# A change to a kernel

A Trainium2 kernel in raw Bass. Each change is traced through the code before it is run; then its result is given, and at the end why.

## The inputs

From the reference program:

~~~python
kernel_name = 'mk_xattn_ffn_d4_seqx_r4_ba49c8'
~~~

The reference program's inputs, by name, type and shape:

~~~text
x: float32 [2, 1024, 256]
ctx_1024: float32 [2, 77, 256]
L0_xattn_Wq: float32 [256, 1024]
L0_xattn_Wkv: float32 [256, 2048]
L0_xattn_Wo: float32 [1024, 256]
L0_xattn_ln1_w: float32 [256]
L0_xattn_ln1_b: float32 [256]
L0_xattn_ln2_w: float32 [256]
L0_xattn_ln2_b: float32 [256]
L0_ffn_Wg: float32 [256, 8]
L0_ffn_bg: float32 [8]
L0_ffn_W1: float32 [8, 256, 256]
L0_ffn_b1: float32 [8, 256]
L0_ffn_W2: float32 [8, 256, 256]
L0_ffn_b2: float32 [8, 256]
L1_xattn_Wq: float32 [256, 256]
L1_xattn_bq: float32 [256]
L1_xattn_Wkv: float32 [512, 256]
L1_xattn_bkv: float32 [512]
L1_xattn_Wo: float32 [256, 256]
L1_xattn_bo: float32 [256]
L1_ffn_router_w: float32 [8, 256]
L1_ffn_router_b: float32 [8]
L1_ffn_temperature: float32 [1]
L1_ffn_wg: float32 [8, 256, 512]
L1_ffn_wp: float32 [8, 256, 512]
L1_ffn_wo: float32 [8, 512, 256]
L2_xattn_wq: float32 [256, 256]
L2_xattn_bq: float32 [256]
L2_xattn_wk: float32 [256, 256]
L2_xattn_bk: float32 [256]
L2_xattn_wv: float32 [256, 256]
L2_xattn_bv: float32 [256]
L2_xattn_wo: float32 [256, 256]
L2_xattn_bo: float32 [256]
L2_ffn_ln1_w: float32 [256]
L2_ffn_ln2_w: float32 [256]
L2_ffn_wq: float32 [256, 256]
L2_ffn_wk: float32 [256, 256]
L2_ffn_wv: float32 [256, 256]
L2_ffn_wo: float32 [256, 256]
L2_ffn_gate_w: float32 [8, 256]
L2_ffn_w1: float32 [8, 512, 256]
L2_ffn_w2: float32 [8, 256, 512]
L2_ffn_w3: float32 [8, 512, 256]
L3_ffn_phi: float32 [256, 64, 32]
L3_ffn_W: float32 [64, 256, 256]
L3_ffn_b: float32 [64, 256]
~~~

## The kernel

This version passes the check below. Parts that the changes do not touch are left out, as marked.

~~~python
from contextlib import ExitStack
import concourse.bass as bass
from concourse import mybir
ALU = mybir.AluOpType
ACT = mybir.ActivationFunctionType
F32 = mybir.dt.float32
F32R = mybir.dt.float32r
U32 = mybir.dt.uint32
AX = mybir.AxisListType
P = 128
B = 2
S = 1024
T = B * S
D = 256
C = D // P
CTX = 77
BLK = 512
NBLK = T // BLK
TILES = T // P
EPS = 1e-5
# ... lines 21 to 27 left out
def zero_rows(engine, cells, zeros, zeroed):
    flat = cells.rearrange("(p r) d -> p (r d)", p=P)
    run = max(n for n in range(1, BLK + 1) if flat.shape[1] % n == 0)
    cells = flat.rearrange("p (k n) -> p k n", n=run)
    engine.dma_start(cells, zeros[:, 0:run].unsqueeze(1).broadcast_to(list(cells.shape))).then_inc(zeroed, 16)
class Scope:
    def __init__(self, nc, stack, stage):
        self.nc, self.stack, self.stage = nc, stack, stage
        self.semaphores = []
        stack.callback(self.clear)
    def clear(self):
        for s in self.semaphores:
            self.nc.gpsimd.sem_clear(s)
    def sb(self, name, shape, dt=F32):
        return self.stack.enter_context(self.nc.sbuf_tensor(f"{self.stage}_{name}", shape, dt))
    def psum(self, name="banks"):
        return self.stack.enter_context(self.nc.psum_tensor(f"{self.stage}_{name}", [P, 8, BLK], F32))
    def sem(self, name):
        self.semaphores.append(self.stack.enter_context(self.nc.semaphore(f"{self.stage}_{name}")))
        return self.semaphores[-1]
def load_stage(nc, stage, pairs):
    with ExitStack() as stack:
        loaded = Scope(nc, stack, stage).sem("loaded")
        with nc.Block() as block:
            @block.sync
            def _(sp):
# ... lines 54 to 74 stand in the diff
                @block.sync
                def _(sp):
                    for dst, src, loaded in early:
                        sp.dma_start(dst, src).then_inc(loaded, 16)
# ... lines 79 to 90 stand in the diff
                    if n + AHEAD < len(jobs) and not rms:
                        mean(n + AHEAD)
                    if n < 0:
# ... lines 94 to 161 stand in the diff
    PIECE = KEYS // 3
    PW = PIECE + 1
    KT = S // P + 1
    QT = S // P
    UNITS = 2 * QT
    RING = 3
    assert PIECE * 3 == KEYS and PIECE % 2
    OWN = [slice(0, DH), slice(DH, P)]
    OTHER = [slice(DH, P), slice(0, DH)]
    AUX = [DH, 0]
    MAX_BANKS = (3, 6, 7)
    DEN_BANKS = (3, 6)
    PIECES = 3 * UNITS
    with ExitStack() as stack:
        sc = Scope(nc, stack, "A")
        wqkv = sc.sb("wqkv", [P, 3, C, P])
        wo = sc.sb("wo", [P, D])
        q_one = sc.sb("q_one", [P, 2, 2, S], F32R)
        q_two = sc.sb("q_two", [P, 2, 2, S], F32R)
# ... lines 181 to 199 stand in the diff
        def units(engine, body, prologue=None):
            if prologue:
                prologue(0, 0)
            for b in range(B):
                body(b, b, b == 0, False)
            with engine.Fori(1, HP - 1) as hp:
# ... lines 206 to 210 left out
        def _(sp):
            def load_in(pair):
                sp.dma_start(wqkv[:, :, :, :], w_qkv[pair].rearrange("o p t c n -> p (o t) c n")).then_inc(s["in_loaded"], 16)
            def load_out(pair):
                sp.dma_start(wo[:, :], w_o[pair].rearrange("o p n -> p (o n)")).then_inc(s["out_loaded"], 16)
            def send_rows(m, b):
                sp.wait_ge(s["rows_ready"], m + 1)
                for j in range(2):
                    sp.dma_start(q_two[AUX[j]:AUX[j] + 1, b, j, :].bitcast(F32).rearrange("o (t n) -> o t n", n=P),
                                 nmax_rows[j * QT:(j + 1) * QT, :].bitcast(F32)).then_inc(s["row_ready"], 16)
            def pair_of_units(hp, pair, following):
                if pair is not None:
                    sp.wait_ge(s["y_ps"], 4 * hp)
                    load_out(pair)
                if following is not None:
                    sp.wait_ge(s["v_ps"], 2 * hp + 2)
                    load_in(following)
# ... lines 228 to 241 stand in the diff
        def _(pe):
            def project(operand, b):
                for blk in range(2):
                    for c in range(C):
                        mm = pe.matmul(ps[:, 6 + blk, :], wqkv[:, operand, c, :],
                                       a[:, c, b * S + blk * BLK:b * S + (blk + 1) * BLK], start=c == 0, stop=c == C - 1)
                return mm
            def project_q(m, b):
                if b == 0:
                    pe.wait_ge(s["in_loaded"], 8 * m + 16)
                wait(pe, s["logden_ready"], 2 * m - 2)
                project(0, b).then_inc(s["q_ps"], 1)
            def project_k(m, b):
                if isinstance(m, int) and m < 2:
                    pe.wait_ge(s["q_lo"], 2 * m + 2)
# ... lines 257 to 376 left out
            def leave_last(n):
                pe.wait_ge(s["heads_ready"], n + 1)
                for c in range(C):
                    if c:
                        pe.wait_ge(s["x_added"], 2 * n + 1)
                    for blk in range(2):
# ... lines 383 to 389 stand in the diff
            def q_hi(m, b):
                act.wait_ge(s["q_ps"], m + 1)
                for j in range(2):
                    act.activation(q_one[OWN[j], b, j, :], bank_pair(6)[OWN[j]], ACT.Copy).then_inc(s["q_hi"], 1)
            def k_hi(m, b):
                act.wait_ge(s["k_ps"], m + 1)
                for j in range(2):
                    act.activation(k_one[OWN[j], b, j, 0:S], bank_pair(6)[OWN[j]], ACT.Copy).then_inc(s["k_hi"], 1)
            def ctx_copy(m, b):
                act.wait_ge(s["ctx_ps"], m + 1)
                for j in range(2):
                    act.activation(k_one[OWN[j], b, j, S:KEYS], ps[OWN[j], 3, 0:CTX], ACT.Copy).then_inc(s["ctx_hi"], 1)
                act.activation(v_tok[0:CTX, b, KT - 1, :], ps[0:CTX, 3, P:2 * P], ACT.Copy).then_inc(s["ctx_v"], 1)
            def v_copy(m, b):
                act.wait_ge(s["v_ps"], m + 1)
                act.activation(v_tok[:, b, 0:KT - 1, :], ps[:, 6:8, :].rearrange("p b (t n) -> p (b t) n", n=P),
                               ACT.Copy).then_inc(s["v_ready"], 1)
# ... lines 407 to 411 left out
            def body(n, b, first, last):
                m, mb = n + 1, 1 - b
                for kt in range(KT):
                    kw = P if kt < KT - 1 else CTX
                    for j in range(2):
# ... lines 417 to 419 left out
                        for blk in range(2):
                            half = 4 * kt + 2 * j + blk
                            act.wait_ge(s["score_ps"], 4 * KT * n + half + 1)
                            act.activation(probs[0:kw, j, kt % RING, blk * BLK:(blk + 1) * BLK], ps[0:kw, half % 3, :],
                                           ACT.Exp, scale=1.0 / 8.0).then_inc(s["exp_ready"], 1)
                        if last:
                            continue
                        if (kt, j) == (0, 0):
                            q_hi(m, mb)
                        if (kt, j) == (2, 0):
                            k_hi(m, mb)
                            ctx_copy(m, mb)
                        if (kt, j) == (2, 1):
                            v_copy(m, mb)
                act.wait_ge(s["den_ps"], n + 1)
                for blk in range(2):
                    act.activation(logden[:, blk * BLK:(blk + 1) * BLK], ps[:, DEN_BANKS[blk], :],
# ... lines 437 to 443 stand in the diff
            def split_q(m, b):
                for j in range(2):
                    dve.wait_ge(s["q_hi"], 2 * m + j + 1)
                    dve.tensor_tensor(q_two[OWN[j], b, j, :], bank_pair(6)[OWN[j]], q_one[OWN[j], b, j, :].bitcast(F32),
                                      ALU.subtract).then_inc(s["q_lo"], 1)
            def repeat_q(m, b):
                for j in range(2):
                    dve.tensor_copy(q_one[OTHER[j], b, j, :], q_one[OWN[j], b, j, :].bitcast(F32)).then_inc(s["q_dup"], 1)
            def prepare_k(m, b):
                for j in range(2):
                    dve.wait_ge(s["k_hi"], 2 * m + j + 1)
                    dve.tensor_tensor(k_one[OTHER[j], b, j, 0:S], bank_pair(6)[OWN[j]], k_one[OWN[j], b, j, 0:S].bitcast(F32),
                                      ALU.subtract).then_inc(s["k_lo"], 1)
                dve.wait_ge(s["ctx_v"], m + 1)
                for j in range(2):
                    dve.wait_ge(s["ctx_hi"], 2 * m + j + 1)
# ... lines 460 to 472 left out
            def add(n, b, c):
                dve.wait_ge(s["y_ps"], 2 * n + c + 1)
                part = x[:, c, b * S:(b + 1) * S]
                dve.tensor_tensor(part, part, bank_pair(6), ALU.add).then_inc(s["x_added"], 1)
            def body(n, b, first, last):
# ... lines 478 to 487 left out
                dve.tensor_tensor(heads[:, :], bank_pair(4), rden[:, :], ALU.mult).then_inc(s["heads_ready"], 1)
                if last:
                    for c in range(C):
                        add(n, b, c)
                    dve.wait_ge(s["x_added"], 2 * n + 2)
            def prologue(m, b):
# ... lines 494 to 506 stand in the diff
            def body(n, b, first, last):
                for kt in range(1, KT):
                    kw = P if kt < KT - 1 else CTX
                    for j in range(2):
                        pool.wait_ge(s["exp_ready"], 4 * KT * n + 4 * kt + 2 * j + 2)
                        if kt == 1:
                            before = probs[:, j, 0, :]
                            wait(pool, s["den_ps"], n)
                        else:
                            before = key_sums[0:kw, j, :]
# ... lines 517 to 520 left out
def chain(engine, sem):
# ... lines 522 to 527 left out
def top_experts(dve, step, order, score, left, index, keep, firsts, onehots, tops):
    wide = [P, TILES, E]
    for k, hot in enumerate(onehots):
        src = left if k else score
# ... lines 532 to 541 left out
def moe(nc, name, kind, func, hidden, pairs, consts, x, y, t, plus, norm):
    K = 1 if kind == "top1" else 2
    KT = K * TILES
# ... lines 545 to 567 left out
    with ExitStack() as stack:
        sc = Scope(nc, stack, name)
# ... lines 570 to 574 left out
        small = [(router_w[:, :, :], t[f"{name}_router_w"]), (order[:, :], t["c_order"]), (tri[:, :], t["c_before"]),
                 (token_c[:, :], t["c_token"]), (slot_c[:, :, :], t["c_slot"][:, 0:SLOTS * H].rearrange("p (i h) -> p i h", h=H)),
                 (steps_c[:, :], t["c_slots"][:, 0:MOST]), (tiles_c[:, :], t["c_tiles"][:, 0:SLOTS]), (part_c[:, :], t["c_part"])]
        bias = temperature = None
        if f"{name}_router_b" in t:
            bias_t = sc.sb("router_b", [P, E])
            small.append((bias_t[:, :], t[f"{name}_router_b"]))
            bias = bias_t[:, :]
# ... lines 583 to 586 left out
        small_loaded = sc.sem("small_loaded")
        norm([(dst, src, small_loaded) for dst, src in small])
# ... lines 589 to 617 left out
        ps = sc.psum()
# ... lines 619 to 637 left out
        block = stack.enter_context(nc.Block())
# ... lines 639 to 650 left out
        def _(sp):
            def load(i):
# ... lines 653 to 740 left out
                                          tile_in[:, i % LOADS, h, c * P:(c + 1) * P], consts["ident"][:, :])
# ... lines 742 to 795 left out
        def _(dve):
# ... lines 797 to 861 left out
            count, tiles, ends, shift, base = (per_e[:, k, :] for k in range(5))
# ... lines 863 to 938 left out
            def leave(i):
# ... lines 940 to 943 left out
                if biased:
                    extra = raw[:, i % RAWS, W_IN + W_OUT + MC:ROW].unsqueeze(1).broadcast_to([P, H, D])
                    left = dve.tensor_tensor(z[:, i % ZS], bank, extra, ALU.add)
                else:
                    left = dve.tensor_tensor(z[:, i % ZS], bank, route[:, i, :, 1:2].broadcast_to([P, H, D]), ALU.mult)
# ... lines 949 to 969 left out
            def add(g):
                dve.wait_ge(s["back_ps"], g + 1)
                part = x[:, :, g * BLK:(g + 1) * BLK]
# ... lines 973 to 1041 left out
def context_attention(nc, name, consts, x, y, ctx, t):
    DH = 16
    GROUPS = 4
    RG = P // GROUPS
    PAIR = 2 * CTX
    STEPS = NBLK * C * 2
    TB = BLK // P
    RING = 3
    with ExitStack() as stack:
        sc = Scope(nc, stack, name)
        w = {k: sc.sb(k, [P, C, D]) for k in ("wk", "wv", "wq", "wo")}
        bias = {k: sc.sb(k, [P, C]) for k in ("bk", "bq", "bv", "bo")}
        half, mark, ones = sc.sb("half", [P, 2]), sc.sb("mark", [P, 2 * C]), sc.sb("ones", [CTX, 2, RG])
        loaded = sc.sem("loaded")
        loads = [(w["wk"][:, :, :], t[f"{name}_wk"]), (bias["bk"][:, :], t[f"{name}_bk"]), (half[:, :], t["c_half"]),
# ... lines 1057 to 1064 left out
        v_tok = sc.sb("v_tok", [CTX, B, 2, C * GROUPS, RG])
        nmax = sc.sb("nmax", [P, TB, GROUPS, RG])
        nmax_rows = sc.sb("nmax_rows", [P, 2, BLK], F32R)
        probs = sc.sb("probs", [CTX, RING, GROUPS, BLK])
# ... lines 1069 to 1071 left out
        ps = sc.psum()
# ... lines 1073 to 1075 left out
        block = stack.enter_context(nc.Block())
# ... lines 1077 to 1295 left out
        def _(pool):
            pool.memset(v_tok[:, :, :, :, :], 0.0).then_inc(s["zeroed"], 1)
            pool.memset(nmax[:, :, :, :], 0.0).then_inc(s["zeroed"], 1)
def self_attention(nc, consts, h, r, t):
    GROUPS, NH, DH = 4, 4, 16
    HR = P // 2
    KT = S // P
    QB = S // BLK
    STEPS = QB * KT
    RING = 3
    AUX = 32
    V0 = 32
    PIECES = NH * KT * QB
    den, y_out, both, spread, value, piece, now, rows = "den", "y", "both", "spread", "value", "piece", "now", "rows"
# ... lines 1310 to 1328 left out
    for i, jobs in others.items():
# ... lines 1330 to 1332 left out
    NEXT = [[job for job in jobs if job[0] in AHEAD or job == (rows, 0)] for jobs in schedule]
    NOW = [[job for job in jobs if job[0] == now or job == (rows, 1)] for jobs in schedule]
    NN, NW, NL = (sum(map(len, plan)) for plan in (NEXT, NOW, [LEAVING]))
# ... lines 1336 to 1346 left out
        shift = 0 if plan is NEXT else NN
        return 4 + (shift + place) % 3
    with ExitStack() as stack:
        sc = Scope(nc, stack, "F1")
        w_in = sc.sb("w_in", [P, 2, C, P])
        w_out = sc.sb("w_out", [P, D])
        k_one = sc.sb("k_one", [P, 1])
# ... lines 1354 to 1360 left out
        v_tok = sc.sb("v_tok", [P, B, KT, P])
        probs = sc.sb("probs", [P, RING, NH, BLK])
        part_max = sc.sb("part_max", [P, NH * KT, QB])
# ... lines 1364 to 1370 left out
        ps = sc.psum()
# ... lines 1372 to 1374 left out
        block = stack.enter_context(nc.Block())
# ... lines 1376 to 1397 left out
            def load_in(g):
                sp.dma_start(w_in[:, :, :, :], t["F1_w_in"][g].rearrange("o p t c n -> p (o t) c n")).then_inc(s["in_loaded"], 16)
            def load_out(g):
                sp.dma_start(w_out[:, :], t["F1_w_out"][g].rearrange("o p n -> p (o n)")).then_inc(s["out_loaded"], 16)
# ... lines 1402 to 1432 left out
        def _(pe):
            def fill(kind, i, m, mb, left, base, place, plan=None):
# ... lines 1435 to 1453 left out
                elif kind == value:
                    for at, kt in enumerate(VALUES[i]):
                        t0 = mb * S + kt * P
# ... lines 1457 to 1530 left out
        def _(act):
# ... lines 1532 to 1540 left out
            def body(n, b, first, last):
                base, plan = first_job(n, first), jobs_of(first, last)
                for i, jobs in enumerate(plan):
                    if i >= RING:
                        act.wait_ge(s["pv_ps"], STEPS * n + i - RING + 1)
                    for pair in range(NH // 2):
                        heads_at = slice(2 * pair, 2 * pair + 2)
                        act.wait_ge(s["score_ps"], NH * STEPS * n + NH * i + 2 * pair + 2)
                        act.activation(probs[:, i % RING, heads_at, :], ps[:, heads_at, :], ACT.Exp,
                                       scale=DH ** -0.5).then_inc(s["exp_ready"], 1)
# ... lines 1551 to 1562 left out
        def _(dve):
# ... lines 1564 to 1566 left out
            def empty(kind, i, m, mb, left, base, place, plan):
# ... lines 1568 to 1579 left out
                elif kind == y_out:
                    c, blk = divmod(i, QB)
                    part = h[:, c, mb * S + blk * BLK:mb * S + (blk + 1) * BLK]
# ... lines 1583 to 1635 left out
def align_stage(nc, consts, x, y, ctx, t):
# ... lines 1637 to 1652 left out
    with ExitStack() as whole:
# ... lines 1654 to 1657 left out
        with ExitStack() as stack:
# ... lines 1659 to 1661 left out
            norm = sc.sb("norm", [CTX, B])
# ... lines 1663 to 1670 left out
            def _(pool):
                pool.memset(fill[:, :], BIG).then_inc(s["filled"], 1)
                for c in range(C):
                    pool.tensor_tensor(ctx_sq[:, c, :], ctx[:, c, :], ctx[:, c, :], ALU.mult).then_inc(s["ctx_squared"], 1)
                pool.memset(total[:, :, :], BIG).then_inc(s["wave_filled"], 1)
                pool.memset(cost_wave[:, :, :], BIG).then_inc(s["wave_filled"], 1)
            @block.scalar
            def _(act):
                for n in range(NBLK):
                    act.activation(y_sq[:, :, n * BLK:(n + 1) * BLK], y[:, :, n * BLK:(n + 1) * BLK], ACT.Square)\
                       .then_inc(s["y_squared"], 1)
                for n in range(NBLK):
                    act.wait_ge(s["dist_ready"], n + 1)
                    act.activation(cost[:, n * BLK:(n + 1) * BLK], dist[:, n % 2, :], ACT.Sqrt).then_inc(s["cost_ready"], 1)
# ... lines 1685 to 1738 left out
        with ExitStack() as stack:
# ... lines 1740 to 1747 left out
            ctx_hi, ctx_lo = sc.sb("ctx_hi", [CTX, B, D], F32R), sc.sb("ctx_lo", [CTX, B, D], F32R)
# ... lines 1749 to 1759 left out
            def _(pool):
                pool.memset(path[:, :, :], 0.0).then_inc(s["path_zeroed"], 1)
                pool.memset(move[:, 0, SLOTS, :], 1.0).then_inc(s["move_zeroed"], 1)
                pool.memset(move[:, 1, SLOTS, :], 0.0).then_inc(s["move_zeroed"], 1)
                pool.memset(left[:, SLOTS, :], 0.0).then_inc(s["move_zeroed"], 1)
            @block.sync
            def _(sp):
                sp.dma_start(ctx_rows[:, :, :], t["G_ctx_rows"]).then_inc(s["ctx_loaded"], 16)
                sp.wait_ge(s["path_zeroed"], 1)
                sp.dma_start(path[:, SLOTS, :], t["G_end"]).then_inc(s["end_loaded"], 16)
                for first, last in ((LATE, SLOTS), (0, LATE)):
                    sp.wait_ge(s["path_ready"], SLOTS - first)
                    for b in range(B):
                        sp.dma_start(skewed(path_dram, b, first, last), path[32 * b:32 * b + CK, first:last, 0:W])\
                          .then_inc(path_stored[b], 16)
                for b in range(B):
                    sp.wait_ge(path_stored[b], 32)
                    sp.dma_start(path_rows[:, b, :].bitcast(F32), straight(path_dram, b)).then_inc(path_loaded[b], 16)
            @block.scalar
            def _(act):
                act.wait_ge(s["ctx_loaded"], 16)
                act.activation(ctx_hi[:, :, :], ctx_rows[:, :, :], ACT.Copy).then_inc(s["hi_ready"], 1)
            @block.vector
            def _(dve):
# ... lines 1784 to 1826 left out
                for n in range(NBLK):
                    dve.wait_ge(s["out_ps"], n + 1)
                    part = x[:, :, n * BLK:(n + 1) * BLK]
# ... lines 1830 to 1832 left out
            def _(pe):
                pe.wait_ge(s["lo_ready"], 1)
                for n in range(NBLK):
                    b, blk = divmod(n, S // BLK)
                    if blk == 0:
                        pe.wait_ge(path_loaded[b], 16)
                    for c in range(C):
                        for k, part in enumerate((ctx_hi, ctx_lo)):
                            mm = pe.matmul(ps[:, C * n + c, :], part[:, b, c * P:(c + 1) * P],
                                           path_rows[:, b, blk * BLK:(blk + 1) * BLK], start=k == 0, stop=k == 1)
                    mm.then_inc(s["out_ps"], 1)
def slots_stage(nc, consts, x, y, t, phi, phi_loaded, out):
    N, PS = 64, 32
    SL = N * PS
    Q = SL // BLK
    TB = S // P
# ... lines 1849 to 1852 left out
    with ExitStack() as outer:
# ... lines 1854 to 1859 left out
        RING = 3
        staged = mc.sb("staged", [P, B, C, BLK])
        part_max, nmax = mc.sb("part_max", [P, B, TB, Q]), mc.sb("nmax", [P, TILES])
# ... lines 1863 to 1868 left out
        with ExitStack() as stack:
# ... lines 1870 to 1880 left out
            def _(sp):
                def store(q):
                    sp.wait_ge(s["staged_ready"], B * (q + 1))
                    for b in range(B):
                        sp.dma_start(slots_dram[b][:, :, q * BLK:(q + 1) * BLK], staged[:, b]).then_inc(s["stored"], 16)
                for q in range(2, Q):
                    sp.wait_ge(s["logits_ps"], TB * (q - 1))
                    sp.dma_start(phi[:, q % 2], t["H_phi"][q]).then_inc(phi_loaded[q % 2], 16)
                    store(q - 2)
                store(Q - 2)
                sp.wait_ge(s["stored"], 16 * B * (Q - 1))
                sp.dma_start(w[0], t["H_w"][order[0]]).then_inc(w_loaded[0], 16)
# ... lines 1893 to 1901 left out
                                              y[:, c, tile * P:(tile + 1) * P], consts["ident"][:, :])
# ... lines 1903 to 1932 left out
            def _(act):
                for n, (q, m) in enumerate(steps):
                    act.wait_ge(s["logits_ps"], n + 1)
                    act.activation(logits[:, m, q * BLK:(q + 1) * BLK], ps[:, 2 * (n % 2), :], ACT.Copy).then_inc(s["kept0"], 1)
                    act.wait_ge(s["diff_ready"], n + 1)
                    if n >= 2:
                        act.wait_ge(s["slots_ps"], n - 1)
                    for b in range(B):
                        act.activation(dispatch[:, n % 2, b, :], diff[:, n % 2, :], ACT.Sigmoid,
                                       scale=1.0 - 2.0 * b).then_inc(s["dispatch_ready"], 1)
# ... lines 1943 to 1974 left out
            def _(pool):
                for n, (q, m) in enumerate(steps):
                    pool.wait_ge(s["kept0"], n + 1)
                    pool.wait_ge(s["kept1"], n + 1)
                    if n >= 2:
                        pool.wait_ge(s["dispatch_ready"], B * (n - 1))
                    cols = slice(q * BLK, (q + 1) * BLK)
                    pool.tensor_tensor(diff[:, n % 2, :], logits[:, m, cols], logits[:, TB + m, cols],
                                       ALU.subtract).then_inc(s["diff_ready"], 1)
        with ExitStack() as stack:
            sc = Scope(nc, stack, "H2")
            w.append(sc.sb("w", [P, GE, C, D]))
            bias = sc.sb("bias", [P, RING, D])
# ... lines 1988 to 1995 left out
            def group(b, g):
                return slots[b][:, :, g * P:(g + 1) * P]
            @block.sync
            def _(sp):
                def load(i):
# ... lines 2001 to 2060 left out
            def _(act):
                def exp(n):
                    act.activation(logits[:, n, :], logits[:, n, :], ACT.Exp, bias=nmax[:, n:n + 1],
                                   accum_out=total[:, n:n + 1]).then_inc(s["exp_ready"], 1)
                exp(0)
                exp(1)
                for g in range(G):
                    if g + 2 < G:
                        exp(g + 2)
                    act.wait_ge(s["turned_ps"], g + 1)
                    act.activation(logits[:, g, 0:SL // 2], ps[:, 4:6, :].rearrange("p b n -> p (b n)"), ACT.Copy)\
                       .then_inc(s["turned_a"], 1)
                act.wait_ge(s["turned_a"], G)
        middle.close()
        with ExitStack() as stack:
            sc = Scope(nc, stack, "H3")
            RING = 4
# ... lines 2078 to 2085 left out
            def group(b, g):
# ... lines 2087 to 2090 left out
            def split(n, low):
                return share[:, n % RING, low, :].rearrange("p (t k) -> p t k", t=BT)
            @block.sync
            def _(sp):
                for blk in range(NBLK):
                    sp.wait_ge(s["x_added"], blk + 1)
                    cells = (slice(None), slice(None), slice(blk * BLK, (blk + 1) * BLK))
                    sp.dma_start(out[cells], x[cells]).then_inc(s["stored"], 16)
                sp.wait_ge(s["stored"], 16 * NBLK)
            @block.scalar
            def _(act):
                for n, (b, g, half) in enumerate(parts):
                    m = n // HALVES
                    if half == 0:
                        if n >= RING:
                            act.wait_ge(s["used"], n - RING + HALVES)
                        act.activation(made[:, m % (RING // 2), 0], group(b, g), ACT.Copy).then_inc(s["made_hi"], 1)
                    if n >= RING:
                        act.wait_ge(s["used"], n - RING + 1)
                    act.activation(split(n, 0), part_of(b, g, half), ACT.Copy).then_inc(s["share_hi"], 1)
            @block.vector
            def _(dve):
                def add(b):
                    dve.wait_ge(s["used"], HALVES * G * (b + 1))
                    for half in range(HALVES):
                        blk = b * HALVES + half
                        part = x[:, :, blk * BLK:(blk + 1) * BLK]
# ... lines 2118 to 2131 left out
            def _(pe):
                for n, (b, g, half) in enumerate(parts):
                    m = n // HALVES
                    pe.wait_ge(s["made_lo"], m + 1)
                    pe.wait_ge(s["share_lo"], n + 1)
                    for c in range(C):
                        bank = ps[:, C * (b * HALVES + half) + c, :]
                        hi, lo = (made[:, m % (RING // 2), low, c, :] for low in range(2))
                        pe.matmul(bank, hi, share[:, n % RING, 0, :], start=g == 0, stop=False)
                        pe.matmul(bank, hi, share[:, n % RING, 1, :], start=False, stop=False)
                        mm = pe.matmul(bank, lo, share[:, n % RING, 0, :], start=False, stop=g == G - 1)
                    mm.then_inc(s["used"], 1)
def program(nc, t, out):
    t = dict(t)
    for name, K in MOE_CHOICES.items():
        t[f"scratch_{name}_in"] = nc.dram_tensor(f"moe_in_{name}", [slots_of(K) * SLOT, D + ROUTE[K]], F32).ap()
        t[f"scratch_{name}_out"] = nc.dram_tensor(f"moe_out_{name}", [K * T + slots_of(K) * SLOT, D], F32).ap()
    with ExitStack() as stack:
        sc = Scope(nc, stack, "g")
        x = sc.sb("x", [P, C, T])
        y = sc.sb("y", [P, C, T])
        ctx = sc.sb("ctx", [P, C, B * CTX])
        t["soft_raw_loaded"] = [sc.sem(f"raw_loaded{n}") for n in range(3)]
        t["soft_scattered"] = sc.sem("scattered")
        t["soft_z_stored"] = [sc.sem(f"z_stored{n}") for n in range(3)]
# ... lines 2157 to 2197 stand in the diff
        norm_stage(nc, "nG", consts, norm_jobs(x, y))
        align_stage(nc, consts, x, y, ctx, t)
        with ExitStack() as layer:
            ls = Scope(nc, layer, "H0")
            phi = ls.sb("phi", [P, 2, C, BLK])
            phi_loaded = [ls.sem(f"phi_loaded{n}") for n in range(2)]
            norm_stage(nc, "nH", consts, norm_jobs(x, y), early=[(phi[:, n], t["H_phi"][n], phi_loaded[n]) for n in range(2)])
            slots_stage(nc, consts, x, y, t, phi, phi_loaded, out)
def lay_out(np, i):
# ... lines 2207 to 2210 left out
    def router(w):
        return np.pad(rows(w), ((0, 0), (0, 0), (0, P // NBLK - E)))
    def column(v):
        return v.reshape(-1, P).T
    def everywhere(v):
        return np.broadcast_to(v, (P,) + v.shape)
    def experts(name, w_in, w_out, *biases):
        w = np.stack(w_in, axis=1)
        parts = [w.reshape(E, len(w_in), C, P, -1).transpose(0, 3, 1, 2, 4), w_out.reshape(E, -1, P, D).transpose(0, 2, 1, 3),
                 *biases]
# ... lines 2221 to 2227 stand in the diff
         "c_token": np.arange(T, dtype=np.float32).reshape(TILES, P).T,
         "c_slot": np.arange(SLOTS_MAX * SLOT, dtype=np.float32).reshape(-1, P).T,
         "c_order": everywhere(np.arange(E, 0, -1, dtype=np.float32))}
    for k in ("ln1_w", "ln1_b", "ln2_w", "ln2_b"):
        t["L0_xattn_" + k] = column(i["L0_xattn_" + k])
    wq, wkv = i["L0_xattn_Wq"], i["L0_xattn_Wkv"]
    stacked = np.stack([wq, wkv[:, :1024], wkv[:, 1024:]])
    t["A_wqkv"] = stacked.reshape(3, C, P, 8, P).transpose(3, 2, 0, 1, 4)
    t["A_wo"] = i["L0_xattn_Wo"].reshape(8, P, D)
# ... lines 2237 to 2260 left out
    wo = np.zeros((4, 4, 32, D), np.float32)
# ... lines 2262 to 2276 left out
    k_one = np.zeros((2, 64, 1), np.float32)
# ... lines 2278 to 2306 left out
~~~

## The check

Each version is built for the chip and then run in the instruction-level simulator with its race detector on. The run must end, and the outputs must be finite and agree with the reference within bounds. A version can fail by a data race, a semaphore race, a deadlock, NaN or inf, wrong values, a read of memory that it has not written, or a refusal by the build. The simulator fills memory that was never written with NaN and refuses most reads of bytes that still belong to an earlier tile. The race detector takes semaphore waits and drains, with what follows from them, as order. Queue order serves between TensorE's matmuls and transposes, except in the row-tile case below; on another engine it does not order a compute instruction's write after an earlier compute instruction's read, whatever the distance. It also counts as data races, when nothing orders them, two engines on one PSUM bank and 32-partition quadrant, reads included; two matmuls from different row tiles of one tiling mode into one bank and quadrant; and two Pool instructions in which different Q7 cores both read or both write the same 16 partitions, the cores being counted from each operand's start partition. A wait on an engine's compute instruction covers its earlier compute instructions. Most reads of SBUF or PSUM bytes last written under another tensor's name are refused, padding included.

## Change 1, to the kernel above

~~~diff
--- before.py
+++ after.py
@@ -54,21 +54,25 @@
                 for dst, src in pairs:
                     sp.dma_start(dst, src).then_inc(loaded, 16)
                 sp.wait_ge(loaded, 16 * len(pairs))
-def norm_stage(nc, stage, consts, jobs, rms=False, early=()):
-    GROUP = 4
-    groups = [range(n, min(n + GROUP, len(jobs))) for n in range(0, len(jobs), GROUP)]
+def norm_stage(nc, stage, consts, jobs, rms=False, early=(), arrivals=None, small=None, meanwhile=None):
+    GROUP = 5
+    assert len(jobs) <= GROUP
     with ExitStack() as stack:
         sc = Scope(nc, stack, stage)
         squared = sc.sb("squared", [P, GROUP, C, BLK])
         logvar = sc.sb("logvar", [P, GROUP, BLK])
         rstd = sc.sb("rstd", [P, GROUP, BLK])
+        again = [n for n, job in enumerate(jobs) if job[6] is not None]
+        logvar2, rstd2 = (sc.sb(n, [P, GROUP, BLK]) if again else None for n in ("logvar2", "rstd2"))
+        first_log = sc.sb("first_log", [P, 1])
         ps = sc.psum()
         mean_ready, centred_ready, squared_ready = sc.sem("mean_ready"), sc.sem("centred_ready"), sc.sem("squared_ready")
         var_ready, log_ready, rstd_ready = sc.sem("var_ready"), sc.sem("log_ready"), sc.sem("rstd_ready")
-        normed, scaled = sc.sem("normed"), sc.sem("scaled")
-        affine = [n for n, job in enumerate(jobs) if job[4] is not None]
+        log2_ready, rstd2_ready, scaled = sc.sem("log2_ready"), sc.sem("rstd2_ready"), sc.sem("scaled")
+        normed, shifted = sc.sem("normed"), sc.sem("shifted")
+        eps, twice_eps = consts["eps"][:, 0:1], consts["eps"][:, 1:2]
         def centred(n):
-            src, dst, t0, w, _, _ = jobs[n]
+            src, dst, t0, w = jobs[n][:4]
             return (src if rms else dst)[:, :, t0:t0 + w]
         with nc.Block() as block:
             if early:
@@ -79,12 +83,11 @@
             @block.tensor
             def _(pe):
                 def mean(n):
-                    src, _, t0, w, _, _ = jobs[n]
-                    if n >= GROUP:
-                        pe.wait_ge(centred_ready, n - GROUP + 1)
+                    src, _, t0, w = jobs[n][:4]
+                    for semaphore, value in arrivals[n] if arrivals else []:
+                        pe.wait_ge(semaphore, value)
                     for c in range(C):
-                        mm = pe.matmul(ps[:, n % GROUP, 0:w], consts["mean"][:, :], src[:, c, t0:t0 + w],
-                                       start=c == 0, stop=c == C - 1)
+                        mm = pe.matmul(ps[:, n, 0:w], consts["mean"][:, :], src[:, c, t0:t0 + w], start=c == 0, stop=c == C - 1)
                     mm.then_inc(mean_ready, 1)
                 AHEAD = 2
                 for n in range(-AHEAD, len(jobs)):
@@ -94,68 +97,75 @@
                         continue
                     w = jobs[n][3]
                     pe.wait_ge(squared_ready, n + 1)
-                    if n >= GROUP:
-                        pe.wait_ge(log_ready, n - GROUP + 1)
                     for c in range(C):
-                        mm = pe.matmul(ps[:, GROUP + n % GROUP, 0:w], consts["mean"][:, :], squared[:, n % GROUP, c, 0:w],
-                                       start=c == 0, stop=c == C - 1)
+                        mm = pe.matmul(ps[:, n, 0:w], consts["mean"][:, :], squared[:, n, c, 0:w], start=c == 0, stop=c == C - 1)
                     mm.then_inc(var_ready, 1)
             @block.vector
             def _(dve):
-                for group in groups:
-                    for n in group if not rms else []:
-                        src, dst, t0, w, _, _ = jobs[n]
-                        dve.wait_ge(mean_ready, n + 1)
-                        dve.tensor_tensor(centred(n), src[:, :, t0:t0 + w],
-                                          ps[:, n % GROUP, 0:w].unsqueeze(1).broadcast_to([P, C, w]),
-                                          ALU.subtract).then_inc(centred_ready, 1)
-                    for n in group:
-                        _, dst, t0, w, _, _ = jobs[n]
-                        dve.wait_ge(rstd_ready, n + 1)
+                if small:
+                    dve.wait_ge(*small)
+                for n in range(len(jobs)) if not rms else []:
+                    src, dst, t0, w = jobs[n][:4]
+                    dve.wait_ge(mean_ready, n + 1)
+                    dve.tensor_tensor(centred(n), src[:, :, t0:t0 + w], ps[:, n, 0:w].unsqueeze(1).broadcast_to([P, C, w]),
+                                      ALU.subtract).then_inc(centred_ready, 1)
+                for n, (_, dst, t0, w, scale, _, also) in enumerate(jobs):
+                    if also is not None:
+                        dst2, scale2 = also
+                        dve.wait_ge(rstd2_ready, n + 1)
+                        for c in range(C):
+                            dve.scalar_tensor_tensor(out=dst2[:, c, t0:t0 + w], in0=centred(n)[:, c], scalar=scale2[:, c:c + 1],
+                                                     in1=rstd2[:, n, 0:w], op0=ALU.mult, op1=ALU.mult).then_inc(scaled, 1)
+                        dve.wait_ge(scaled, C * (n + 1))
+                    dve.wait_ge(rstd_ready, n + 1)
+                    if scale is None:
                         dve.tensor_tensor(dst[:, :, t0:t0 + w], centred(n),
-                                          rstd[:, n % GROUP, 0:w].unsqueeze(1).broadcast_to([P, C, w]),
-                                          ALU.mult).then_inc(normed, 1)
+                                          rstd[:, n, 0:w].unsqueeze(1).broadcast_to([P, C, w]), ALU.mult).then_inc(normed, C)
+                        continue
+                    for c in range(C):
+                        dve.scalar_tensor_tensor(out=dst[:, c, t0:t0 + w], in0=centred(n)[:, c], scalar=scale[:, c:c + 1],
+                                                 in1=rstd[:, n, 0:w], op0=ALU.mult, op1=ALU.mult).then_inc(normed, 1)
             @block.scalar
             def _(act):
-                for group in groups:
-                    for n in group:
-                        if not rms:
-                            act.wait_ge(centred_ready, n + 1)
-                        if n >= GROUP:
-                            act.wait_ge(var_ready, n - GROUP + 1)
-                        act.activation(squared[:, n % GROUP, :, 0:jobs[n][3]], centred(n), ACT.Square).then_inc(squared_ready, 1)
-                    for n in group:
-                        w = jobs[n][3]
-                        act.wait_ge(var_ready, n + 1)
-                        act.activation(logvar[:, n % GROUP, 0:w], ps[:, GROUP + n % GROUP, 0:w], ACT.Ln,
-                                       bias=consts["eps"][:, 0:1]).then_inc(log_ready, 1)
-                    for n in group:
-                        w = jobs[n][3]
-                        act.wait_ge(log_ready, n + 1)
-                        if n >= GROUP:
-                            act.wait_ge(normed, n - GROUP + 1)
-                        act.activation(rstd[:, n % GROUP, 0:w], logvar[:, n % GROUP, 0:w], ACT.Exp,
-                                       scale=-0.5).then_inc(rstd_ready, 1)
-            if affine:
+                if small:
+                    act.wait_ge(*small)
+                act.activation(first_log[:, :], eps, ACT.Ln)
+                for n in range(len(jobs)):
+                    if not rms:
+                        act.wait_ge(centred_ready, n + 1)
+                    act.activation(squared[:, n, :, 0:jobs[n][3]], centred(n), ACT.Square).then_inc(squared_ready, 1)
+                for n, job in enumerate(jobs):
+                    w, twice = job[3], job[5] is not None and job[5][1]
+                    act.wait_ge(var_ready, n + 1)
+                    if n in again:
+                        act.activation(logvar2[:, n, 0:w], ps[:, n, 0:w], ACT.Ln, bias=twice_eps,
+                                       scale=1.0 + EPS).then_inc(log2_ready, 1)
+                    if twice:
+                        act.activation(logvar[:, n, 0:w], ps[:, n, 0:w], ACT.Ln, bias=twice_eps, scale=1.0 + EPS).then_inc(log_ready, 1)
+                    else:
+                        act.activation(logvar[:, n, 0:w], ps[:, n, 0:w], ACT.Ln, bias=eps).then_inc(log_ready, 1)
+                for n, job in enumerate(jobs):
+                    w = job[3]
+                    if n in again:
+                        act.wait_ge(log2_ready, n + 1)
+                        act.activation(rstd2[:, n, 0:w], logvar2[:, n, 0:w], ACT.Exp, scale=-0.5).then_inc(rstd2_ready, 1)
+                    act.wait_ge(log_ready, n + 1)
+                    act.activation(rstd[:, n, 0:w], logvar[:, n, 0:w], ACT.Exp, scale=-0.5).then_inc(rstd_ready, 1)
+                for n, (_, dst, t0, w, _, shift, _) in enumerate(jobs):
+                    for c in range(C) if shift is not None else []:
+                        act.wait_ge(normed, C * n + c + 1)
+                        act.activation(dst[:, c, t0:t0 + w], dst[:, c, t0:t0 + w], ACT.Identity,
+                                       bias=shift[0][:, c:c + 1]).then_inc(shifted, 1)
+            if meanwhile:
                 @block.gpsimd
                 def _(pool):
-                    for n in affine:
-                        _, dst, t0, w, scale, shift = jobs[n]
-                        pool.wait_ge(normed, n + 1)
-                        for c in range(C):
-                            part = dst[:, c, t0:t0 + w]
-                            if shift is None:
-                                pool.tensor_scalar(part, part, scale[:, c:c + 1], None, ALU.mult).then_inc(scaled, 1)
-                            else:
-                                pool.tensor_scalar(part, part, scale[:, c:c + 1], shift[:, c:c + 1],
-                                                   ALU.mult, ALU.add).then_inc(scaled, 1)
-                    pool.wait_ge(scaled, C * len(affine))
-def norm_jobs(src, dst, scale=None, shift=None):
-    return [(src, dst, n * BLK, BLK, scale, shift) for n in range(NBLK)]
+                    meanwhile(pool)
+def norm_jobs(src, dst, scale=None, shift=None, twice=False, also=None):
+    return [(src, dst, n * BLK, BLK, scale, None if shift is None else (shift, twice), also) for n in range(NBLK)]
 def wait(engine, semaphore, value):
     if not isinstance(value, int) or value > 0:
         engine.wait_ge(semaphore, value)
-def latent_attention(nc, consts, x, a, ctx_n, w_qkv, w_o, t, zeros, slots_zeroed):
+def latent_attention(nc, consts, x, a, ctx_n, w_qkv, w_o, t, zeros, slots_zeroed, norm):
     HP = 8
     DH = 64
     KEYS = S + CTX
@@ -181,19 +191,33 @@
         k_one = sc.sb("k_one", [P, 2, 2, KEYS + 1], F32R)
         k_two = sc.sb("k_two", [P, 2, 2, KEYS + 1], F32R)
         v_tok = sc.sb("v_tok", [P, 2, KT, P])
-        probs = sc.sb("probs", [P, 2, RING, S])
-        key_sums = sc.sb("key_sums", [P, 2, S])
         part_max = sc.sb("part_max", [P, UNITS, 3])
         nmax = sc.sb("nmax", [P, UNITS])
         nmax_rows = sc.sb("nmax_rows", [UNITS, P], F32R)
+        zeroed, ones_set, in_loaded, out_loaded = (sc.sem(n) for n in "zeroed ones_set in_loaded out_loaded".split())
+        def clear(pool):
+            pool.memset(zeros[:, :], 0.0)
+            for buf in (k_two, q_two, k_one):
+                pool.memset(buf[:, :, :, :].bitcast(F32), 0.0).then_inc(zeroed, 1)
+            pool.wait_ge(zeroed, 3)
+            for j in range(2):
+                pool.memset(k_two[AUX[j]:AUX[j] + 1, :, j, :].bitcast(F32), 1.0).then_inc(ones_set, 1)
+            pool.wait_ge(ones_set, 2)
+            pool.memset(v_tok[:, :, :, :], 0.0)
+            pool.memset(part_max[:, :, :], 0.0)
+        norm([(wqkv[:, :, :, :], w_qkv[slice(0, 1)].rearrange("o p t c n -> p (o t) c n"), in_loaded),
+              (wo[:, :], w_o[slice(0, 1)].rearrange("o p n -> p (o n)"), out_loaded)], clear)
+        probs = sc.sb("probs", [P, 2, RING, S])
+        key_sums = sc.sb("key_sums", [P, 2, S])
         logden = sc.sb("logden", [P, S])
         rden = sc.sb("rden", [P, S])
         heads = sc.sb("heads", [P, S])
         ps = sc.psum()
-        names = """zeroed in_loaded out_loaded q_ps q_hi q_dup q_lo k_ps k_hi k_lo v_ps v_ready ctx_ps ctx_hi ctx_lo ctx_v
+        names = """q_ps q_hi q_dup q_lo k_ps k_hi k_lo v_ps v_ready ctx_ps ctx_hi ctx_lo ctx_v
                    k_second piece_ps piece_max nmax_ready rows_ps rows_ready row_ready score_ps exp_ready
                    pv_ps summed den_ps logden_ready rden_ready heads_ready y_ps x_added"""
         s = {n: sc.sem(n) for n in names.split()}
+        s["in_loaded"], s["out_loaded"] = in_loaded, out_loaded
         def bank_pair(b):
             return ps[:, b:b + 2, :].rearrange("p b n -> p (b n)")
         block = stack.enter_context(nc.Block())
@@ -228,14 +252,13 @@
                 send_rows(2 * hp + 1, 1)
                 if following is not None:
                     send_rows(2 * hp + 2, 0)
-            load_in(slice(0, 1))
-            load_out(slice(0, 1))
             send_rows(0, 0)
             pair_of_units(0, None, slice(1, 2))
             zero_rows(sp, t["scratch_D_in"], zeros, slots_zeroed)
             with sp.Fori(1, HP - 1) as hp:
                 pair_of_units(hp, bass.ds(hp, 1), bass.ds(hp + 1, 1))
             pair_of_units(HP - 1, slice(HP - 1, HP), None)
+            zero_rows(sp, t["scratch_B_in"], zeros, slots_zeroed)
             zero_rows(sp, t["scratch_F_in"], zeros, slots_zeroed)
             sp.wait_ge(slots_zeroed, 16 * len(MOE_CHOICES))
         @block.tensor
@@ -383,7 +406,6 @@
                         mm = pe.matmul(ps[:, 6 + blk, :], wo[:, c * P:(c + 1) * P], heads[:, blk * BLK:(blk + 1) * BLK],
                                        start=True, stop=True)
                     mm.then_inc(s["y_ps"], 1)
-            pe.wait_ge(s["zeroed"], 7)
             units(pe, body, prologue)
         @block.scalar
         def _(act):
@@ -437,7 +459,6 @@
                                    ACT.Ln).then_inc(s["logden_ready"], 1)
                 act.wait_ge(s["logden_ready"], 2 * n + 2)
                 act.activation(rden[:, :], logden[:, :], ACT.Exp, scale=-1.0).then_inc(s["rden_ready"], 1)
-            act.wait_ge(s["zeroed"], 7)
             units(act, body, prologue)
         @block.vector
         def _(dve):
@@ -494,13 +515,6 @@
                 split_q(m, b)
                 repeat_q(m, b)
                 prepare_k(m, b)
-            for buf in (q_two, k_one, k_two, v_tok):
-                dve.memset(buf[:, :, :, :] if buf is v_tok else buf[:, :, :, :].bitcast(F32), 0.0).then_inc(s["zeroed"], 1)
-            dve.wait_ge(s["zeroed"], 4)
-            for j in range(2):
-                dve.memset(k_two[AUX[j]:AUX[j] + 1, :, j, :].bitcast(F32), 1.0).then_inc(s["zeroed"], 1)
-            dve.memset(part_max[:, :, :], 0.0).then_inc(s["zeroed"], 1)
-            dve.wait_ge(s["zeroed"], 7)
             units(dve, body, prologue)
         @block.gpsimd
         def _(pool):
@@ -2157,41 +2171,41 @@
         t["soft_fetches"], t["soft_scatters"], t["soft_stores"] = [0, 0, 0], [0], [0, 0, 0]
         names = ["mean", "ident", "ones"]
         consts = {n: sc.sb(n, [P, P]) for n in names}
-        consts["eps"] = sc.sb("eps", [P, 1])
-        load_stage(nc, "load", [(x[:, :, :], t["x"]), (ctx[:, :, :], t["ctx"]), (consts["eps"][:, :], t["c_eps"])]
-                   + [(consts[n][:, :], t["c_" + n]) for n in names])
+        consts["eps"] = sc.sb("eps", [P, 2])
         with ExitStack() as layer:
             ls = Scope(nc, layer, "A0")
             ctx_n = ls.sb("ctx_n", [P, C, B * CTX])
             lnw = {k: ls.sb(k, [P, C]) for k in ("ln1_w", "ln1_b", "ln2_w", "ln2_b")}
-            load_stage(nc, "loadA", [(v[:, :], t["L0_xattn_" + k]) for k, v in lnw.items()])
             zeros = ls.sb("zeros", [P, BLK])
-            zeros_ready, slots_zeroed = ls.sem("zeros_ready"), ls.sem("slots_zeroed")
-            with nc.Block() as block:
-                @block.vector
-                def _(dve):
-                    dve.memset(zeros[:, :], 0.0).then_inc(zeros_ready, 1)
-                @block.scalar
-                def _(act):
-                    act.wait_ge(zeros_ready, 1)
-                    zero_rows(act, t["scratch_B_in"], zeros, slots_zeroed)
-            norm_stage(nc, "nA1", consts, norm_jobs(x, y))
-            norm_stage(nc, "nA2", consts, norm_jobs(y, y, scale=lnw["ln2_w"], shift=lnw["ln2_b"])
-                       + [(ctx, ctx_n, 0, B * CTX, lnw["ln1_w"], lnw["ln1_b"])])
-            latent_attention(nc, consts, x, y, ctx_n, t["A_wqkv"], t["A_wo"], t, zeros, slots_zeroed)
+            slots_zeroed, small_loaded, ctx_loaded = ls.sem("slots_zeroed"), ls.sem("small_loaded"), ls.sem("ctx_loaded")
+            x_loaded = [ls.sem(f"x_loaded{n}") for n in range(NBLK)]
+            def x_block(n):
+                return slice(None), slice(None), slice(n * BLK, (n + 1) * BLK)
+            small = [(consts["mean"][:, :], t["c_mean"]), (consts["eps"][:, :], t["c_eps"])] \
+                + [(v[:, :], t["L0_xattn_" + k]) for k, v in lnw.items()]
+            loads = [(*small[0], small_loaded)] + [(x[x_block(n)], t["x"][x_block(n)], x_loaded[n]) for n in range(NBLK)] \
+                + [(dst, src, small_loaded) for dst, src in small[1:]] + [(ctx[:, :, :], t["ctx"], ctx_loaded)] \
+                + [(consts[n][:, :], t["c_" + n], ctx_loaded) for n in ("ident", "ones")]
+            arrivals = [[(small_loaded, 16 * len(small)), (x_loaded[n], 16)] for n in range(NBLK)] + [[(ctx_loaded, 48)]]
+            jobs = norm_jobs(x, y, scale=lnw["ln2_w"], shift=lnw["ln2_b"], twice=True) \
+                + [(ctx, ctx_n, 0, B * CTX, lnw["ln1_w"], (lnw["ln1_b"], False), None)]
+            def latents_norm(early, meanwhile):
+                norm_stage(nc, "nA", consts, jobs, early=loads + early, arrivals=arrivals,
+                           small=(small_loaded, 16 * len(small)), meanwhile=meanwhile)
+            latent_attention(nc, consts, x, y, ctx_n, t["A_wqkv"], t["A_wo"], t, zeros, slots_zeroed, latents_norm)
         moe(nc, "B", "top1", ACT.Gelu, D, 1, consts, x, y, t, [],
             lambda early: norm_stage(nc, "nB", consts, norm_jobs(x, y), early=early))
         context_attention(nc, "C", consts, x, y, ctx, t)
         moe(nc, "D", "sinkhorn", ACT.Relu, 2 * D, 2, consts, x, y, t, [y],
             lambda early: norm_stage(nc, "nD", consts, norm_jobs(x, y), early=early))
         context_attention(nc, "E", consts, x, y, ctx, t)
-        norm_stage(nc, "nF", consts, norm_jobs(x, y))
         with ExitStack() as layer:
             ls = Scope(nc, layer, "F0")
             r = ls.sb("r", [P, C, T])
             lnw = {k: ls.sb(k, [P, C]) for k in ("ln1_w", "ln2_w")}
-            load_stage(nc, "loadF", [(v[:, :], t["F_" + k]) for k, v in lnw.items()])
-            norm_stage(nc, "nF1", consts, norm_jobs(y, r, scale=lnw["ln1_w"]), rms=True)
+            lnw_loaded = ls.sem("lnw_loaded")
+            norm_stage(nc, "nF", consts, norm_jobs(x, y, also=(r, lnw["ln1_w"])), small=(lnw_loaded, 32),
+                       early=[(v[:, :], t["F_" + k], lnw_loaded) for k, v in lnw.items()])
             self_attention(nc, consts, y, r, t)
             moe(nc, "F", "top2", ACT.Silu, 2 * D, 2, consts, x, r, t, [y],
                 lambda early: norm_stage(nc, "nF2", consts, norm_jobs(y, r, scale=lnw["ln2_w"]), rms=True, early=early))
@@ -2221,7 +2235,7 @@
         t[name + "_w"] = np.concatenate([part.reshape(E * P, -1) for part in parts], axis=1)
     t = {"x": feat(i["x"].reshape(T, D)), "ctx": feat(i["ctx_1024"].reshape(B * CTX, D)),
          "c_mean": np.full((P, P), 1.0 / D, np.float32), "c_ident": np.eye(P, dtype=np.float32),
-         "c_ones": np.ones((P, P), np.float32), "c_eps": np.full((P, 1), EPS, np.float32),
+         "c_ones": np.ones((P, P), np.float32), "c_eps": everywhere(np.array([EPS, EPS * EPS], np.float32)),
          "c_before": np.triu(np.ones((P, P), np.float32), 1), "c_part": np.arange(P, dtype=np.float32).reshape(P, 1),
          "c_slots": everywhere(np.arange(0, T, SLOT, dtype=np.float32)),
          "c_tiles": everywhere(np.arange(SLOTS_MAX, dtype=np.float32)),
~~~

### Trace

**Step 1. The hunks.**
- `norm_stage`: GROUP becomes 5 with one slot per job. Mean and variance share bank n. `logvar2`/`rstd2`, `first_log` and new semaphores appear, and `eps` has two columns.
- PE: `arrivals` waits are added; the modulo slots and reuse waits go.
- DVE: it centres all jobs, then writes the optional second output, then the scaled output. `normed` steps by C or by 1.
- ACT: all squares, then logs, exps and shifts. Pool runs `meanwhile` only.
- `latent_attention`: norm moves inside, `clear(pool)` zeroes the buffers, and the `zeroed` >= 7 waits go. The wqkv/wo first loads move to `early`, and scratch_B zeroing moves to SP.
- `program`: load stages merge, with per-block x semaphores; F uses `also`. `lay_out`: `c_eps` is [P,2].

**Step 2. Are banks reused safely?**
`mean(n)` writes `ps[:, n]`, DVE reads it for centring n, and then the variance matmul writes the same bank. The variance waits `squared_ready` n+1. That square waited `centred_ready` n+1, incremented by the DVE read. For n=0 and n=4 the chain is the same, on banks 0 and 4. The Ln reads wait `var_ready` n+1, and nothing writes the bank after that. Under `rms` no mean is issued. Every bank access is ordered.

**Step 3. Can the engines block each other?**
PE issues mean0, mean1, mean2, then waits squared 1 and issues var0. After that come mean3, squared 2, var1, mean4, squared 3, var2, and so on. DVE centres 0..4 in order and needs only means. ACT squares 0..4 and needs only centred. Square 1 needs mean0, issued long before. The last square needs mean4, issued before var2, which needs squared 3 only. Logs follow squares, exps follow logs, and DVE's second loop follows exps. There is no cycle.

**Step 4. Loads in A.**
`small` has 6 entries (mean, eps, four lnw), so the full count is 96. PE waits 96 and `x_loaded[0]` 16 before mean(0). DVE and ACT wait the same 96 before using scale, shift and eps. Job 4 waits `ctx_loaded` 48, from ctx, ident and ones: exactly three DMAs. Each wait is for the total, so partial completions cannot satisfy it. `arrivals` has 5 lists for 5 jobs. DVE reads x block n after `mean_ready`, behind PE's wait on that block.

**Step 5. In-place writes.**
For A, DVE overwrites y with `scalar_tensor_tensor` while ACT squared y earlier. The `rstd_ready` n+1 wait traces back through log, var and squared to that read, and to DVE's own centring write. ACT's Identity waits `normed` C*n+c+1. With +1 per op, n=0,c=0 gives 1 and n=4,c=1 gives 10, the exact position of the write.

For F, two ops read y into r, then `dve.wait_ge(scaled, C * (n + 1))` (2 at n=0, 8 at n=3) precedes the overwrite of y. `rstd2_ready` has one increment per job because all four are in `again`. That write-after-read is covered by the wait.

**Step 6. Is the fused arithmetic right?**
First norm: c/sqrt(v+e). Its variance is v/(v+e), so the second norm gives c/sqrt(v + e(v+e)) = c/sqrt((1+e)v + e²). The code uses `scale=1.0 + EPS` and bias column 1 = EPS*EPS. ctx has twice False and takes column 0. For F, y keeps the plain rstd while r takes the double form times ln1_w; RMS of a centred y has the same variance expression. `everywhere` of a 2-vector gives [128,2]. The values agree.

**Step 7. Does `clear` on Pool race between Q7 cores?**
The full memsets start at partition 0, so core 4 writes partitions 64..79. `k_two[64:65]` starts at 64, so core 0 writes there: a different core on the same 16 partitions. `pool.wait_ge(zeroed, 3)` stands between and covers the three memsets and `zeros`. The j=1 memset is core 0 on partition 0, disjoint from j=0's partition. The v_tok memset again has core 4 on 64..79, but `ones_set` 2 is waited first. The Trainium skill's GPSIMD reference says program order does not hold the cores to each other, and these waits supply that order. The last two memsets share one core mapping.

**Step 8. Removed waits on `zeroed` 7.**
PE, ACT and DVE in A's block relied on them. The memsets now sit in the norm's block, which ends before A's block opens. v_tok and part_max carry no increment, so the block end must finish Pool's work. In the earlier code the last `normed` write of DVE had no waiter in its block, yet PE read y in the next block, and Pool cleared `normed` after the block. Block end therefore orders engines with completion there. A Pool-only exception is not visible. The same boundary covers ACT's unwaited `shifted`.

**Step 9. First writes under new names.**
q_two, k_one, k_two, v_tok and part_max are all zeroed, the same set as before. `probs` and later tensors are allocated after norm's tensors are freed and are not read by norm. wqkv and wo are loaded under semaphores in scope A: PE waits `in_loaded` 16 at m=0. The `out_loaded` wait is in left-out lines. `zeros` is written in the norm's block, and SP reads it in A's.

**Step 10. Zeroed scratch.**
D, B and F make three increments of 16. The wait is 16*len(MOE_CHOICES), whose definition is left out; the former code also made three. B is zeroed before A ends, ahead of moe B.

**Step 11. Space.**
Norm tensors: squared 20 KiB plus 10+10, so 40 KiB, or 60 with the second pair. At A: x, y 32; ctx, ctx_n, consts and zeros about 6; wqkv/wo 4; q 32; k 34.4; v_tok 9; the rest 1. That is about 159 KiB with norm. F: 48+4+60, about 112. Both are well under 208. Inside moe the growth is 8 KiB and the total cannot be formed.

**Step 12. Operand legality.**
`scalar_tensor_tensor` takes two fp32 SBUF inputs and a [P,1] scalar, all starting at partition 0. Pool touches SBUF only. `then_inc(normed, C)` increments by 2 from a compute instruction. The Trainium skill's overview lists compute increments as 1, so this is the one unusual encoding. Nobody waits on `normed` in those stages, since no shift is present, so its value cannot mislead a wait. Whether the builder accepts 2 is not shown.

**Step 13. Weighing.**
No ordering, value or space fault was found. The riskiest new access is the Pool one-partition memset over another core's bytes, closed by `pool.wait_ge(zeroed, 3)` and `pool.wait_ge(ones_set, 2)`. Remaining doubts are the increment of 2 and the block end covering Pool's last memsets. The forecast is a pass.

Verdict before the run: it passes the check (chance of passing: 77 in 100).

### Result

The version passed the check.

## Why change 1 passed

A near version failed with a data race:

~~~text
RaceCondition: Serialization hazard (Pool instruction with Q7 core 4 writing SBUF partitions 64-79 then Pool instruction with Q7 core 0 writing SBUF partitions 64-79): the earlier instruction is Pool instruction #8 and engine Pool is only synchronized with Pool instructions through #6 when the current instruction issues; two Q7 cores both reading, or both writing, the same 16 SBUF partitions at the same time can corrupt data and hang the Pool engine (seen on trn2 hardware). Make the Pool engine wait for the earlier instruction's completion before it issues the current one.
Earlier instruction:
[cut]
~~~

From that version to this one:

~~~diff
--- before.py
+++ after.py
@@ -117,4 +117,5 @@
                             dve.scalar_tensor_tensor(out=dst2[:, c, t0:t0 + w], in0=centred(n)[:, c], scalar=scale2[:, c:c + 1],
                                                      in1=rstd2[:, n, 0:w], op0=ALU.mult, op1=ALU.mult).then_inc(scaled, 1)
+                        dve.wait_ge(scaled, C * (n + 1))
                     dve.wait_ge(rstd_ready, n + 1)
                     if scale is None:
@@ -199,7 +200,8 @@
             for buf in (k_two, q_two, k_one):
                 pool.memset(buf[:, :, :, :].bitcast(F32), 0.0).then_inc(zeroed, 1)
-            pool.wait_ge(zeroed, 1)
+            pool.wait_ge(zeroed, 3)
             for j in range(2):
                 pool.memset(k_two[AUX[j]:AUX[j] + 1, :, j, :].bitcast(F32), 1.0).then_inc(ones_set, 1)
+            pool.wait_ge(ones_set, 2)
             pool.memset(v_tok[:, :, :, :], 0.0)
             pool.memset(part_max[:, :, :], 0.0)
~~~

The place most likely to break is `clear(pool)`. Each full memset starts at partition 0, so Q7 core 4 writes partitions 64-79. The one-row memset of `k_two[AUX[j]:AUX[j] + 1, ...]` with `AUX[0]` = 64 starts at 64, so core 0 writes there.

The rule comes from the message and the check: two Q7 cores must not, in two Pool instructions, both write the same 16 partitions unless a wait or an explicit drain on the Pool engine stands between them. The Trainium skill's GPSIMD reference agrees that consecutive Pool instructions are no barrier between cores.

The near version waited only `pool.wait_ge(zeroed, 1)`, which the `k_two` memset meets, with `q_two` and `k_one` still open. The message says Pool was synchronized through #6 while the earlier instruction is #8. Likely #6 is the `k_two` memset, #8 the `k_one` memset, and the current instruction the one-row memset at 64.

`pool.wait_ge(zeroed, 3)` covers all three. Those cores meet again when the full `v_tok` memset follows the row at 64, and `pool.wait_ge(ones_set, 2)` stands there. A version lacking only that second wait was not run. In the kernel before the change these memsets ran on `dve`, so no Q7 cores took part.

The trace in hindsight. The forecast was right. Step 7 decided it: it named core 4 against core 0 on 64..79 and both closing waits, which is the hazard the near version's message reports.



Step 8 inferred from the earlier code that the block end completes Pool's unwaited `v_tok` and `part_max` memsets. Steps 9, 10 and 11 left the `out_loaded` wait, the `MOE_CHOICES` definition and the moe space total to unprinted lines. The pass settles, for build and simulator, the `then_inc(normed, C)` increment of 2, the block-end inference, the three-way `slots_zeroed` count and the space. It settles none of these for the chip.

To carry over. When memsets move from the Vector engine to Pool, work out from each operand's start partition which Q7 core touches each 16 partitions. Where a full-height write and a one-row write at 64 meet, check that a wait or an explicit drain on the Pool engine between them covers every earlier overlapping instruction, not just the first.
